# A change to a kernel

A Trainium2 kernel in Tile. Each change is traced through the code before it is run; then its result is given, and at the end why.

## The inputs

The reference program's inputs, by name, type and shape:

~~~text
L0_attn_x: float32 [32, 256, 128]
L0_attn_norm_gamma: float32 [128]
L0_attn_norm_beta: float32 [128]
L0_attn_in_w: float32 [128, 768]
L0_attn_in_b: float32 [768]
L0_attn_conv_w: float32 [256, 1, 3]
L0_attn_conv_b: float32 [256]
L0_attn_A_log: float32 [256, 64]
L0_attn_B_p: float32 [256, 64]
L0_attn_C_p: float32 [256, 64]
L0_attn_D_p: float32 [256]
L0_attn_out_w: float32 [256, 128]
L0_attn_out_b: float32 [128]
L0_ffn_gate_w: float32 [16, 128]
L0_ffn_Wg: float32 [16, 256, 128]
L0_ffn_Wu: float32 [16, 256, 128]
L0_ffn_Wd: float32 [16, 128, 256]
L0_ffn_Ws_g: float32 [256, 128]
L0_ffn_Ws_u: float32 [256, 128]
L0_ffn_Ws_d: float32 [128, 256]
L1_attn_qkv_w: float32 [128, 384]
L1_attn_qkv_b: float32 [384]
L1_attn_gate_w: float32 [128, 128]
L1_attn_gate_b: float32 [128]
L1_attn_ln_g: float32 [128]
L1_attn_ln_b: float32 [128]
L1_ffn_gate_w: float32 [128, 8]
L1_ffn_gate_b: float32 [8]
L1_ffn_w1: float32 [8, 128, 512]
L1_ffn_b1: float32 [8, 512]
L1_ffn_w2: float32 [8, 512, 128]
L1_ffn_b2: float32 [8, 128]
L1_ffn_ws1: float32 [128, 512]
L1_ffn_bs1: float32 [512]
L1_ffn_ws2: float32 [512, 128]
L1_ffn_bs2: float32 [128]
L2_attn_W_dq: float32 [128, 32]
L2_attn_W_uq: float32 [32, 128]
L2_attn_W_dkv: float32 [128, 32]
L2_attn_W_uk: float32 [32, 128]
L2_attn_W_uv: float32 [32, 128]
L2_attn_W_o: float32 [128, 128]
L2_ffn_base_W: float32 [128, 128]
L2_ffn_base_b: float32 [128]
L2_ffn_shared_A: float32 [16, 128]
L2_ffn_shared_B: float32 [128, 16]
L2_ffn_routed_A: float32 [6, 16, 128]
L2_ffn_routed_B: float32 [6, 128, 16]
L2_ffn_router_W: float32 [6, 128]
L2_ffn_router_b: float32 [6]
L3_attn_W_in: float32 [128, 128]
L3_attn_b_in: float32 [128]
L3_attn_W_out: float32 [128, 128]
L3_attn_b_out: float32 [128]
L3_attn_decay: float32 []
L3_attn_mix: float32 []
L3_ffn_in_proj_w: float32 [384, 128]
L3_ffn_in_proj_b: float32 [384]
L3_ffn_out_proj_w: float32 [128, 128]
L3_ffn_out_proj_b: float32 [128]
L3_ffn_ln1_g: float32 [128]
L3_ffn_ln1_b: float32 [128]
L3_ffn_ln2_g: float32 [128]
L3_ffn_ln2_b: float32 [128]
L3_ffn_w_group: float32 [128, 4]
L3_ffn_b_group: float32 [4]
L3_ffn_w_expert: float32 [4, 128, 2]
L3_ffn_b_expert: float32 [4, 2]
L3_ffn_w1: float32 [8, 128, 256]
L3_ffn_b1: float32 [8, 256]
L3_ffn_w2: float32 [8, 256, 128]
L3_ffn_b2: float32 [8, 128]
~~~

## The kernel

This version passes the check below. Parts that the changes do not touch are left out, as marked.

~~~python
import itertools
from contextlib import ExitStack
import numpy as np
import concourse.bass as bass
import concourse.tile as tile
from concourse import mybir
from concourse.masks import make_identity
F32 = mybir.dt.float32
BF16 = mybir.dt.bfloat16
F32R = mybir.dt.float32r
AF = mybir.ActivationFunctionType
ALU = mybir.AluOpType
AX = mybir.AxisListType
PSUM = bass.MemoryType.PSUM
DRAM = bass.MemoryType.DRAM
P = 128
NB, SEQ, D = 32, 256, 128
NT = NB * SEQ // P
NBLK = NT // 4
LN_EPS = 1e-5
NEG = -1e30
class Ctx:
    def __init__(self, tc, ins, es):
        self.tc, self.nc, self.ins = tc, tc.nc, ins
        nc = self.nc
        self.cp = es.enter_context(tc.tile_pool(name="persist", bufs=1))
        cp = self.cp
        self.x = cp.tile([P, NT, D], F32, name="x_sb")
        self.ident = cp.tile([P, P], F32, name="ident")
# ... lines 30 to 38 left out
    def pool(self, es, name, bufs=1, space=None):
        kw = {} if space is None else {"space": space}
        return es.enter_context(self.tc.tile_pool(name=name, bufs=bufs, **kw))
# ... lines 42 to 70 left out
    def split(self, pool, t, m, name):
        nc = self.nc
        shape = list(t.shape)
        hi, mid, out = (pool.tile(shape, BF16, name=f"{n}_{name}") for n in ("hi", "mid", "rows"))
# ... lines 75 to 82 left out
    def norm(self, pool, tag, double=False):
        return Norm(self, pool, tag, double)
    def ln_stats(self, pool, src, tag, double=False):
# ... lines 86 to 89 left out
    def normed(self, out, j, mean, r, src=None):
        src = self.x if src is None else src
        self.nc.vector.tensor_scalar(
            out, src[:, j, :], mean[:, j : j + 1], r[:, j : j + 1], ALU.subtract, ALU.mult
        )
    def transpose4(self, ps, xn):
        for i in range(4):
            self.nc.tensor.transpose(ps[:, i * P : (i + 1) * P], xn[:, i, :], self.ident)
    def block_rows(self, pool, name, n):
        nc = self.nc
        m = pool.tile([P, n], F32, name=name)
        nc.vector.tensor_reduce(
            m, self.ident.rearrange("p (n k) -> p n k", n=n), axis=AX.X, op=ALU.add
        )
        return m
    def softmax(self, pool, out, lg):
        nc = self.nc
        n, k = lg.shape[1:]
        m = pool.tile([P, n], F32, name=f"sm_{n}")
        nc.vector.tensor_reduce(m, lg, axis=AX.X, op=ALU.max)
        nc.vector.tensor_sub(out, lg, m.unsqueeze(2).to_broadcast([P, n, k]))
        nc.scalar.activation(out, out, AF.Exp)
        nc.vector.tensor_reduce(m, out, axis=AX.X, op=ALU.add)
        nc.vector.reciprocal(m, m)
        nc.vector.tensor_mul(out, out, m.unsqueeze(2).to_broadcast([P, n, k]))
    def causal(self, pool, name="tri"):
# ... lines 116 to 118 left out
        nc.gpsimd.affine_select(
            out=m, in_=m, pattern=[[1, P]], compare_op=ALU.is_ge, fill=0.0, base=0,
# ... lines 121 to 123 left out
    def beaten(self, pool, v):
# ... lines 125 to 128 left out
        for at in (0, half):
            part = v[:, at : at + half, :]
            beat = pool.tile([P, half, k, k], F32, name=f"beat{k}")
            nc.gpsimd.memset(beat, 0.0)
            for e in range(k):
                for lo, hi, op in ((0, e, ALU.is_gt), (e + 1, k, ALU.is_ge)):
                    if lo < hi:
                        nc.vector.tensor_tensor(
                            beat[:, :, lo:hi, e],
                            part[:, :, e : e + 1].to_broadcast([P, half, hi - lo]),
                            part[:, :, lo:hi], op,
                        )
            nc.vector.tensor_reduce(m[:, at : at + half, :], beat, axis=AX.X, op=ALU.add)
# ... lines 142 to 146 left out
    def to_channels(self, dst, pp, wk, stats, affine=None):
        nc = self.nc
        for blk in range(NBLK):
            xn = wk.tile([P, 4, D], F32, name="xn")
# ... lines 151 to 153 left out
            self.transpose4(t, xn)
            if affine is None:
                nc.scalar.copy(dst[:, blk, :], t)
            else:
                nc.scalar.activation(
                    dst[:, blk, :], t, AF.Identity, bias=affine[1], scale=affine[0]
# ... lines 160 to 204 stand in the diff
        self.K, self.tag, self.ranks = K, tag, ranks
        self.groups = ranks * NT * P // self.GROUP + self.NE
        self.count = self.groups * self.GROUP
        dram = K.pool(es, tag + "slots", 1, DRAM)
        self.rows = dram.tile([self.count, self.WIDE], F32, name=f"{tag}_rows")
        self.back = dram.tile([self.count + ranks * NT * P, D], F32, name=f"{tag}_back")
    def fill(self, pool):
        nc = self.K.nc
        n = 4
        blank = [pool.tile([P, n, self.WIDE], F32, name=f"blank{i}") for i in range(2)]
        for t in blank:
            nc.gpsimd.memset(t, 0.0)
        rows = self.rows.rearrange("(t p) w -> p t w", p=P)
        for i in range(self.count // P // n):
            t = blank[i % 2]
            nc.gpsimd.iota(
                t[:, :, D], pattern=[[P, n]], base=i * n * P, channel_multiplier=1,
                allow_small_or_imprecise_dtypes=True,
            )
            nc.gpsimd.dma_start(rows[:, i * n : i * n + n, :], t)
    def places(self, pool, psum, picks):
        K, NE, G = self.K, self.NE, self.GROUP
        nc = K.nc
        whole = picks[0]
        for m in picks[1:]:
# ... lines 230 to 237 left out
        nc.gpsimd.affine_select(
            out=first, in_=every, pattern=[[1, P]], compare_op=ALU.is_gt, fill=0.0, base=0,
            channel_multiplier=-1,
        )
        before = psum.tile([P, NE, NT], F32, name="before")
        total = psum.tile([P, NE, NT], F32, name="total")
        nc.tensor.matmul(before, first, taken, start=True, stop=True)
# ... lines 245 to 249 left out
        nc.vector.tensor_tensor_scan(
            sums.rearrange("p e n -> p (e n)"), go_on.rearrange("p e n -> p (e n)"),
            total.rearrange("p e n -> p (e n)"), 0.0, ALU.mult, ALU.add,
# ... lines 253 to 260 left out
        nc.vector.tensor_tensor(
            over, sums[:, :, NT - 1 : NT].to_broadcast([P, NE, most]),
            steps.unsqueeze(1).to_broadcast([P, NE, most]), ALU.is_gt,
        )
        need = pool.tile([P, NE], F32, name="need")
        nc.vector.tensor_reduce(need, over, axis=AX.X, op=ALU.add)
        end = pool.tile([P, NE], F32, name="end")
        nc.vector.tensor_tensor_scan(end, every[:, 0:NE], need, 0.0, ALU.mult, ALU.add)
# ... lines 269 to 296 left out
        nc.vector.tensor_reduce(which, past, axis=AX.X, op=ALU.add)
        return out, which
    def free(self, key, ins):
        self.K.tc.declare_no_dep(ins, group=key, reason="rows that differ")
# ... lines 301 to 311 left out
    def experts(self, w_all, group_of, F, act):
        K, tag = self.K, self.tag
        nc = K.nc
        N, FC = self.GROUP // P, F // P
# ... lines 316 to 318 left out
        with ExitStack() as ps:
# ... lines 320 to 325 left out
            def fetch(g):
                at = nc.vector.value_load(
# ... lines 328 to 338 left out
                xT = gp.tile([P, N * P], F32, name="xT")
                nc.vector.tensor_copy(xT, t)
                state[g] = [w, xs, place, xT]
            def rise(g):
                w, _, _, xT = state[g]
# ... lines 344 to 357 left out
            def fall(g):
                w, xs, place, _, h = state.pop(g)
# ... lines 360 to 381 left out
        K = self.K
# ... lines 383 to 391 left out
    def send_all(self, slots, row, weight):
        nc = self.K.nc
        for i in range(self.ranks):
            for blk in range(NBLK):
# ... lines 396 to 402 left out
                for j in range(4 * blk, 4 * blk + 4):
                    self.send(slots[i], j, row[:, j, :])
def l0_attn(K):
    nc, ins = K.nc, K.ins
    DI, NS, KW = 256, 64, 384
    GC = 4
    with ExitStack() as es:
# ... lines 410 to 414 left out
        sp = K.pool(es, "a0", 1)
        wk = K.pool(es, "a0w", 2)
        tp = K.pool(es, "a0tp", 6)
        dram = K.pool(es, "a0d", 1, DRAM)
        a_t = K.load(sp, "a0_A")
# ... lines 420 to 427 left out
        nc.sync.dma_start(cw, ins["a0_conv_w"].partition_broadcast(P))
# ... lines 429 to 432 left out
        for n in range(3):
            nc.sync.dma_start(cwr[4 * n : 4 * n + 3], ins["a0_conv_w"])
            nc.sync.dma_start(cwr[4 * n + 3 : 4 * n + 4], ins["a0_conv_b"])
            nc.sync.dma_start(inb[4 * n : 4 * n + 3], ins["a0_in_bu"].partition_broadcast(3))
        out_w = K.load(sp, "a0_out_w", ins["a0_out_w"].rearrange("(c p) d -> p c d", p=P), [P, 2, D])
# ... lines 438 to 444 left out
        for n in range(3):
            for row, t in ((0, 0), (2, SEQ - 1)):
                nc.gpsimd.affine_select(
                    out=valid, in_=valid, pattern=[[1, SEQ]], compare_op=ALU.not_equal, fill=0.0,
# ... lines 449 to 451 left out
        es1 = ExitStack()
        kp_pool = K.pool(es1, "a0k", 1)
        kpad = dram.tile([DI, KW], F32, name="kpad")
        y_d = [dram.tile([P, NB, SEQ], F32, name=f"y_d{c}") for c in range(2)]
        E = 16
# ... lines 457 to 468 stand in the diff
            nc.gpsimd.iota(
                back[:, k, :], pattern=[[-step, E]], base=step * (E - 1), channel_multiplier=0,
                allow_small_or_imprecise_dtypes=True,
            )
        nc.vector.tensor_scalar_min(a_t, a_t, 69.0)
        nc.scalar.activation(a_t, a_t, AF.Exp)
        nc.vector.tensor_scalar_mul(a_t, a_t, -1.0)
        nc.vector.scalar_tensor_tensor(b_t, b_t, 0.5, c_t, ALU.mult, ALU.mult)
        room = us[1].rearrange("p c h b -> p (c h b)")
# ... lines 478 to 491 stand in the diff
        def impulse(h):
            kp = pk.tile([P, P // GC, E], F32, name="kp")
            rows = slice(64 * h, 64 * h + 64)
            for q in range(P // GC):
                for i in range(GC):
                    c = GC * q + i
                    nc.tensor.matmul(
                        kp[32 * i : 32 * i + 32, q, :],
                        twice[rows, c].rearrange("p k e -> p (k e)"),
                        waves[0][rows, c, :], start=True, stop=True,
                        tile_position=(64 * h, 32 * i),
                    )
            qs = slice(h * P // GC, (h + 1) * P // GC)
            kk = kp_pool.tile([P, P // GC, E], F32, name=f"kk{h}")
            nc.vector.tensor_copy(kk, kp)
            nc.vector.scalar_tensor_tensor(
                kk[:, :, E - 1], d_m[:, qs], 0.5, kk[:, :, E - 1], ALU.mult, ALU.add
            )
            for i in range(GC):
                dst = bass.AP(
                    kpad.tensor, kpad.offset + (h * P + i) * KW, [[E, E], [GC * KW, P // GC], [1, E]]
                )
                nc.sync.dma_start(dst, kk[32 * i : 32 * i + E])
        norm = K.norm(sp, "a0", double=True)
        r1 = sp.tile([P, NT], F32, name="r1")
        nb = sp.tile([P, NT], F32, name="nb")
        def finish(lo, hi):
            norm.close(lo, hi)
            s = slice(lo, hi)
            nc.vector.tensor_scalar_add(r1[:, s], norm.r[:, s], 1.0)
            nc.vector.scalar_tensor_tensor(
                nb[:, s], norm.mean[:, s], -1.0, norm.r[:, s], ALU.mult, ALU.mult
            )
        norm.take(K.x, 0, 16)
        finish(0, 16)
        wc = sp.tile([P, 3, DI], F32, name="wc")
        nc.vector.tensor_mul(wc, cw, in_w[:, 0:DI].unsqueeze(1).to_broadcast([P, 3, DI]))
# ... lines 529 to 537 left out
        py = K.pool(es, "a0py", 2, PSUM)
# ... lines 539 to 542 left out
        def prepare(blk):
            xn = xw.tile([P, 4, D], F32, name="xn")
            for i in range(4):
                K.normed(xn[:, i, :], blk * 4 + i, norm.mean, norm.r2)
            for j in range(blk * 4, blk * 4 + 4):
                nc.scalar.activation(
                    K.x[:, j, :], K.x[:, j, :], AF.Identity, bias=nb[:, j : j + 1],
                    scale=r1[:, j : j + 1],
# ... lines 551 to 553 left out
            nc.vector.tensor_scalar(
                hT[:, 2 * blk : 2 * blk + 2, 1 : SEQ + 1],
                t.rearrange("p (b s) -> p b s", b=2), gamma, beta, ALU.mult, ALU.add,
# ... lines 557 to 576 left out
        def fetch(c, g):
            for q in range(2):
                c0 = 8 * g + GC * q
                tz = fetched[c, g, q] = tp.tile([P, GC, SEQ], F32, name="tz")
                src = bass.AP(
                    kpad.tensor, kpad.offset + (c * P + c0) * KW, [[1, P], [KW, GC], [1, SEQ]]
                )
                nc.sync.dma_start(tz, src)
        def respond(c, g):
            yp = py.tile([P, 2, SEQ], F32, name="yp")
            for q in range(2):
                tz = fetched.pop((c, g, q))
# ... lines 589 to 597 left out
            ys = wk.tile([P, 2, SEQ], F32, name="ys")
            if g % 2:
                nc.vector.tensor_copy(ys, yp)
            else:
                nc.scalar.copy(ys, yp)
            nc.sync.dma_start(
                y_d[c][8 * g : 8 * g + 8].rearrange("(q i) b t -> (i b) q t", i=GC), ys
# ... lines 605 to 618 stand in the diff
        for blk in range(NBLK):
            project(1, blk)
            if blk + 2 < NBLK:
                fetch(0, blk + 2)
            else:
                fetch(1, blk + 2 - NBLK)
            respond(0, blk)
        es1.close()
# ... lines 627 to 630 left out
        def gate(c, blk):
            yt = yw.tile([P, 2, SEQ], F32, name="yt")
            nc.sync.dma_start(yt, y_d[c][:, 2 * blk : 2 * blk + 2, :])
            rhs = hT[:, 2 * blk : 2 * blk + 2, 1 : SEQ + 1]
            v = pg.tile([P, 512], F32, name="v")
            g = pg.tile([P, 512], F32, name="g")
            at = DI + c * P
            nc.tensor.matmul(v, in_w[:, at : at + P], rhs, start=True, stop=True)
            nc.tensor.matmul(g, in_w[:, at + DI : at + DI + P], rhs, start=True, stop=True)
            sv = gw.tile([P, 512], F32, name="sv")
            th = gw.tile([P, 2, SEQ], F32, name="th")
            nc.scalar.activation(sv, v, AF.Silu, bias=bias_v[:, c : c + 1])
            nc.scalar.activation(
                th.rearrange("p b t -> p (b t)"), g, AF.Tanh, bias=half_g[:, c : c + 1], scale=0.5
            )
            z = gw.tile([P, 512], F32, name="z")
# ... lines 647 to 653 stand in the diff
            if c == 0:
                nc.tensor.matmul(
                    o, ones3, obias.unsqueeze(1).to_broadcast([3, 4, D]), start=True, stop=False
                )
            for i in range(4):
                nc.tensor.matmul(
                    o[:, i, :], z[:, i * P : (i + 1) * P], out_w[:, c, :],
                    start=c > 0, stop=c > 0 or i == 3,
                )
            xb = K.x[:, blk * 4 : blk * 4 + 4, :]
# ... lines 664 to 671 stand in the diff
            for blk in range(NBLK):
                if c == 0:
                    if blk + 2 < NBLK:
                        fetch(1, blk + 2)
                    respond(1, blk)
                z = gate(c, blk)
# ... lines 678 to 681 left out
def l0_ffn(K):
    nc, ins = K.nc, K.ins
    NE, CAP, F = 16, 32, 256
    ES = NE * CAP
    norm = K.norm_of_x
    with ExitStack() as es:
# ... lines 688 to 692 left out
        sp = K.pool(es, "f0", 1)
        gate_w = K.load(sp, "f0_gate_w")
        wsg = K.load(sp, "f0_wsg")
        wsu = K.load(sp, "f0_wsu")
        wsd = K.load(sp, "f0_wsd", ins["f0_wsd"].rearrange("(c p) d -> p c d", p=P), [P, 2, D])
        tab = sp.tile([P, 4, 2, 8, 4], F32, name="tab")
        nmr = sp.tile([P, NT], F32, name="nmr")
        nc.vector.scalar_tensor_tensor(nmr, norm.mean, -1.0, norm.r, ALU.mult, ALU.mult)
        same_e = sp.tile([P, NE], F32, name="same_e")
        nc.vector.tensor_reduce(
            same_e, K.ident.rearrange("p (b e) -> p e b", e=NE), axis=AX.X, op=ALU.add
        )
        sel_b = sp.tile([P, 8, P], BF16, name="sel_b")
        nc.vector.tensor_copy(
            sel_b,
            K.block_rows(sp, "blk8", 8).unsqueeze(2).to_broadcast([P, 8, P]),
# ... lines 709 to 711 left out
        nc.vector.tensor_copy(
            rep,
            K.ident[0:64, 0:64].rearrange("p (k s) -> p k s", k=2).unsqueeze(2)
            .to_broadcast([64, 2, 4, CAP]),
        )
        tok = sp.tile([P, 2], F32, name="tok")
        nc.gpsimd.iota(
            tok, pattern=[[P, 2]], base=0, channel_multiplier=1,
            allow_small_or_imprecise_dtypes=True,
        )
        pos = sp.tile([P, SEQ], F32, name="pos")
        nc.gpsimd.iota(
# ... lines 724 to 729 stand in the diff
            return (
                K.load(ew, "f0_wg", ins["f0_wg"][e]),
                K.load(ew, "f0_wu", ins["f0_wu"][e]),
                K.load(ew, "f0_wd", ins["f0_wd"][e].rearrange("(c p) d -> p c d", p=P), [P, 2, D]),
            )
        experts = [expert(0), expert(1)]
        with ExitStack() as ts:
# ... lines 737 to 778 stand in the diff
                return s
            def choose(q, s):
                vi = wk.tile([P, 2, CAP], F32, name="vi")
                iu = wk.tile([P, CAP], mybir.dt.uint32, name="iu")
                for k in range(CAP // 8):
                    m = vi[:, 1, 8 * k : 8 * k + 8]
                    nc.vector.max(m, s)
                    nc.vector.max_index(iu[:, 8 * k : 8 * k + 8], m, s)
                    if k < CAP // 8 - 1:
                        nxt = wk.tile([P, SEQ], F32, name="s")
                        nc.vector.match_replace(nxt, m, s, -1.0)
                        s = nxt
                nc.vector.tensor_copy(vi[:, 0, :], iu)
                bd = bds[q] = wk.tile([P, NE, CAP], BF16, name="bd")
                nc.vector.tensor_mul(
                    bd, vi[:, 0, :].unsqueeze(1).to_broadcast([P, NE, CAP]),
                    same_e.unsqueeze(2).to_broadcast([P, NE, CAP]),
                )
                return vi
            def table(q, vi):
                vt = pt.tile([P, 512], F32, name="t")
                nc.tensor.transpose(vt[0:64, 0:P], vi.rearrange("p k s -> p (k s)"), K.ident)
                vs = wk.tile([64, P], F32, name="vs")
                nc.vector.tensor_copy(vs, vt[0:64, 0:P])
                o = pt.tile([P, 512], F32, name="t")
                for k in range(2):
                    nc.tensor.matmul(
                        o[:, k * P : (k + 1) * P], rep[:, k].rearrange("p a s -> p (a s)"), vs,
                        start=True, stop=True,
                    )
                own = wk.tile([P, 64, 4], F32, name="own")
                nc.vector.tensor_mul(
                    own, o[:, 0:SEQ].rearrange("p (n a) -> p n a", a=4),
                    own4.unsqueeze(1).to_broadcast([P, 64, 4]),
                )
                nc.vector.tensor_reduce(
                    tab[:, q].rearrange("p k b g -> p (k b g)"), own, axis=AX.X, op=ALU.add
                )
            def shared(blk):
                xT = turned.pop(blk)
                h = wk.tile([P, 2, 512], F32, name="h")
                for c in range(2):
                    g = pg.tile([P, 512], F32, name="g")
                    u = pg.tile([P, 512], F32, name="u")
                    cs = slice(c * P, (c + 1) * P)
                    nc.tensor.matmul(g, wsg[:, cs], xT, start=True, stop=True)
                    nc.tensor.matmul(u, wsu[:, cs], xT, start=True, stop=True)
                    nc.scalar.activation(h[:, c, :], g, AF.Gelu)
                    nc.vector.tensor_mul(h[:, c, :], h[:, c, :], u)
                return h
            def lower(blk, h):
                o = pg.tile([P, 4, D], F32, name="o")
                for i in range(4):
                    for c in range(2):
                        nc.tensor.matmul(
                            o[:, i, :], h[:, c, i * P : (i + 1) * P], wsd[:, c, :],
                            start=c == 0, stop=c == 1,
                        )
                xb = K.x[:, 4 * blk : 4 * blk + 4, :]
                nc.vector.tensor_add(xb, xb, o)
            def pick(b):
                ib = px.tile([P, ES], F32, name="xg")
                nc.tensor.matmul(
# ... lines 842 to 848 stand in the diff
                    )
                return picks
            def take(b, picks):
                xg = px.tile([P, ES], F32, name="xg")
                for h in range(2):
                    nc.tensor.matmul(
                        xg, xn[:, 2 * b + h, :], picks[h], start=h == 0, stop=h == 1
                    )
                nc.scalar.copy(
# ... lines 858 to 892 stand in the diff
            po = K.pool(ps, "f0eo", 2, PSUM)
            late = None
            def lower(e, hb, h):
                wd = experts[e][2]
                xe = xs[:, e // 4, 16 * hb : 16 * hb + 16, e % 4, :]
                o = po.tile([P, 512], F32, name="o")
                for c in range(2):
                    nc.tensor.matmul(o, wd[:, c, :], h[:, c, :], start=c == 0, stop=c == 1)
                nc.vector.tensor_copy(xe, o.rearrange("p (b s) -> p b s", b=16))
            for e in range(NE):
                wg, wu, _ = experts[e]
                for hb in range(2):
# ... lines 905 to 914 left out
                    if late:
                        lower(*late)
                    late = (e, hb, h)
                    if hb == 0 and e + 2 < NE:
                        experts.append(expert(e + 2))
            lower(*late)
        norm = K.next_norm()
        with ExitStack() as ps:
            bw = K.pool(ps, "f0b", 3)
            pt = K.pool(ps, "f0bt", 3, PSUM)
            po = K.pool(ps, "f0bo", 3, PSUM)
            def turn(b):
                t = pt.tile([P, 4, D], F32, name="t")
                put = bw.tile([P, 4, SEQ], F32, name="put")
                for g in range(4):
# ... lines 930 to 942 stand in the diff
                for h in range(2):
                    for g in range(4):
                        nc.tensor.matmul(
                            o[:, h, :], put[:, g, h * P : (h + 1) * P], eo[:, g, :],
                            start=g == 0, stop=g == 3,
                        )
                xb = K.x[:, 2 * b : 2 * b + 2, :]
# ... lines 950 to 957 stand in the diff
                    late.append((b, *turn(b)))
                if 0 < b <= NB:
                    give(*late.pop(0))
                if b > 1:
                    sums(b - 2)
def l1_attn(K):
    nc, ins = K.nc, K.ins
    with ExitStack() as es:
        sp = K.pool(es, "a1", 1)
        wk = K.pool(es, "a1w", 3)
# ... lines 968 to 972 left out
        mean, r2 = K.norm_of_x.mean, K.norm_of_x.r2
        xnT = sp.tile([P, NBLK, 512], F32, name="xnT")
        kg = sp.tile([P, NBLK, 512], F32, name="kg")
# ... lines 976 to 983 left out
        with ExitStack() as ps:
            pp = K.pool(ps, "a1pt", 2, PSUM)
            pk = K.pool(ps, "a1pk", 2, PSUM)
            K.to_channels(xnT, pp, wk, (mean, r2), affine=(gamma, beta))
            for blk in range(NBLK):
# ... lines 989 to 992 left out
                sg = wk.tile([P, 512], F32, name="sg")
                nc.scalar.activation(sg, gp, AF.Sigmoid, bias=bg)
                nc.vector.scalar_tensor_tensor(kg[:, blk, :], kp, bk, sg, ALU.add, ALU.mult)
        with ExitStack() as ps:
# ... lines 997 to 1000 left out
            for blk in range(NBLK):
                qp = pq.tile([P, 512], F32, name="qp")
                nc.tensor.matmul(qp, wq, xnT[:, blk, :], start=True, stop=True)
                q = wk.tile([P, 512], F32, name="q")
                k = wk.tile([P, 512], F32, name="k")
                qr = wk.tile([P, 512], F32, name="qr")
                kb = kg[:, blk, :]
                nc.gpsimd.tensor_scalar_min(k, kb, 0.0)
                nc.vector.tensor_scalar(q, qp, bq, 0.0, ALU.add, ALU.min)
                nc.scalar.activation(k, k, AF.Exp)
                nc.scalar.activation(q, q, AF.Exp)
                nc.scalar.activation(qr, qp, AF.Relu, bias=bq)
                nc.vector.scalar_tensor_tensor(k, kb, 0.0, k, ALU.max, ALU.add)
                nc.gpsimd.tensor_add(q, q, qr)
                vp = pv.tile([P, 4, D], F32, name="vp")
                nc.tensor.matmul(
                    vp, K.ones, bv.unsqueeze(1).to_broadcast([1, 4, D]), start=True, stop=False
# ... lines 1018 to 1024 left out
                for b in range(2):
                    c = b * SEQ
                    at = pa.tile([P, 3, P], F32, name="at")
# ... lines 1028 to 1051 left out
def l1_ffn(K):
    nc, ins = K.nc, K.ins
    NE, F = 8, 512
    FC = F // P
    S = K.slots1
    with ExitStack() as es:
        sp = K.pool(es, "f1", 1)
        gate_w = K.load(sp, "f1_gate_w")
# ... lines 1060 to 1072 left out
        mean, r = K.ln_stats(sp, K.x, "f1")
        group_of = sp.tile([1, S.groups], mybir.dt.int32, name="group_of")
        with ExitStack() as fs:
# ... lines 1076 to 1100 left out
            lg = cp.tile([P, NT, NE], F32, name="lg")
            nc.scalar.copy(lg, lp)
            beaten = K.beaten(cp, lg)
            picks = [cp.tile([P, NT, NE], F32, name=f"pick{i}") for i in range(2)]
# ... lines 1105 to 1121 left out
            slots, which = S.places(cp, pl, picks)
# ... lines 1123 to 1159 left out
HEADS, HD = 16, 8
PAIRS = HEADS // 2
ONE = HD
LEAD = 15
FIRST = 2
RING = 4
TOP = 48
def attention(K, es, tag, rows, wq, wk, wv, qb, kb, wo, bias, dst, causal):
    nc = K.nc
    sp = K.pool(es, tag + "s", 1)
# ... lines 1170 to 1191 left out
    if causal:
        H = P // 2
        pick = sp.tile([P, 2, P], BF16, name="pick")
# ... lines 1195 to 1199 left out
        with ExitStack() as ts:
# ... lines 1201 to 1222 left out
            for k, q in zip(keys, qs):
                for j in range(2):
                    at = H * j + 4 * HD
# ... lines 1226 to 1238 left out
    def turn(b):
        x = rows(b)
        t = pm.tile([P, SEQ], F32, name="m")
        for h in range(2):
            nc.tensor.transpose(t[:, h * P : (h + 1) * P], x[:, h, :], K.ident)
        xT_of[b] = xp.tile([P, SEQ], F32, name="xT")
        nc.scalar.copy(xT_of[b], t)
        if bias is not None:
            y = dst[:, 2 * b : 2 * b + 2, :]
            nc.gpsimd.tensor_add(y, y, bias.unsqueeze(1).to_broadcast([P, 2, D]))
    def project(b):
# ... lines 1250 to 1252 left out
        for i, (bias, to) in enumerate(((qb, qs[b % RING]), (kb, keys[b % RING]))):
            half = [hp.tile([P, SEQ], F32R, name=f"half{n}") for n in range(2)]
            hi, lo = half
# ... lines 1256 to 1272 left out
    def contents(b):
        xT = xT_of.pop(b)
# ... lines 1275 to 1286 left out
        for h, (lo, hi) in enumerate(spans):
# ... lines 1288 to 1313 left out
    def lower(b):
        cut = tops.pop(b)
        t = pm.tile([2 * HEADS, 2, P], F32, name="m")
        for h in range(2):
            nc.tensor.transpose(
                t[:, h, :], cut[:, h].rearrange("q i n -> q (i n)"), K.ident
            )
        row = wp.tile([2 * HEADS, SEQ], F32R, name="row")
        nc.vector.tensor_copy(row, t.rearrange("n h q -> n (h q)"))
        for i in range(2):
            for j in range(2):
                r = i * HEADS + j * PAIRS
                at = 64 * j + TOP + i
                nc.sync.dma_start(
                    qs[b % RING][at : at + 1].bitcast(F32), row[r : r + PAIRS].bitcast(F32)
                )
# ... lines 1330 to 1387 left out
    def step(t):
        b, p = t // PAIRS, t % PAIRS
        now = 0 <= t < total
# ... lines 1391 to 1405 left out
        before = b - 1 if 1 <= b <= NB else None
# ... lines 1407 to 1426 left out
    with K.tc.manual_schedule(engines={nc.tensor.engine, nc.scalar.engine, nc.vector.engine}):
# ... lines 1428 to 1433 left out
def l2_attn(K):
    nc, ins = K.nc, K.ins
    DC = 32
    with ExitStack() as es:
        sp = K.pool(es, "a2", 1)
# ... lines 1439 to 1441 left out
        mean, r = K.ln_stats(sp, K.x, "a2")
# ... lines 1443 to 1466 left out
def l2_ffn(K):
    nc, ins = K.nc, K.ins
    NE, R = 6, 16
    NR = R * (NE + 1)
    with ExitStack() as es:
        sp = K.pool(es, "f2", 1)
        wk = K.pool(es, "f2w", 3)
# ... lines 1474 to 1478 left out
        mean, r = K.ln_stats(sp, K.x, "f2")
        xnT = sp.tile([P, NBLK, 512], F32, name="xnT")
        gate = sp.tile([P, NT, NE], F32, name="gate")
        with ExitStack() as ps:
# ... lines 1483 to 1485 left out
            lg = pl.tile([P, NT, NE], F32, name="lg")
# ... lines 1487 to 1498 left out
        nc.vector.tensor_reduce(den, gate, axis=AX.X, op=ALU.add)
# ... lines 1500 to 1534 left out
def l3_attn(K):
    nc, ins = K.nc, K.ins
    with ExitStack() as es:
        sp = K.pool(es, "a3", 1)
        wk = K.pool(es, "a3w", 3)
# ... lines 1540 to 1544 left out
        mean, r = K.ln_stats(sp, K.x, "a3")
# ... lines 1546 to 1559 left out
        for blk in range(NBLK):
# ... lines 1561 to 1588 left out
def l3_ffn(K):
    nc, ins = K.nc, K.ins
    NG, NE, F = 4, 8, 256
    FC = F // P
    S = K.slots3
    with ExitStack() as es:
        sp = K.pool(es, "f3", 1)
        row = sp.tile([P, NT, S.WIDE], F32, name="y")
        y = row[:, :, 0:D]
        with ExitStack() as ps:
            wp = K.pool(ps, "f3w", 1)
            mean, r = K.ln_stats(wp, K.x, "f3")
# ... lines 1601 to 1608 left out
            wq, wk, wv = qkv[:, 0:P], qkv[:, P : 2 * P], qkv[:, 2 * P :]
# ... lines 1610 to 1625 left out
        sp = K.pool(es, "f3m", 1)
# ... lines 1627 to 1636 left out
        gate_w = K.load(sp, "f3_gate_w")
# ... lines 1638 to 1644 left out
        with ExitStack() as ps:
# ... lines 1646 to 1650 left out
            mean, r = K.ln_stats(gp, y, "f3a")
# ... lines 1652 to 1659 left out
            for blk in range(NBLK):
# ... lines 1661 to 1667 left out
                nc.scalar.copy(yT, t)
                for i in range(4):
                    h, j = (4 * blk + i) // n, (4 * blk + i) % n
                    nc.tensor.matmul(
                        ge[:, h, j, :], yT[:, i * P : (i + 1) * P], gate_w,
                        start=False, stop=j == n - 1,
                    )
            lg = gp.tile([P, NT, NG], F32, name="lg")
            le = gp.tile([P, NT, NE], F32, name="le")
            for h in range(2):
                nc.scalar.copy(lg[:, h * n : (h + 1) * n, :], ge[:, h, :, 0:NG])
                nc.scalar.copy(le[:, h * n : (h + 1) * n, :], ge[:, h, :, NG:])
            le2 = le.rearrange("p n (g e) -> p (n g) e", e=2)
            K.softmax(gp, lg, lg)
            K.softmax(gp, le2, le2)
            top_g, top_e = K.top(gp, lg, 1), K.top(gp, le2, 1)
            pick = gp.tile([P, NT, NE], F32, name="pick")
            nc.vector.tensor_mul(
                pick.rearrange("p n (g e) -> p (n g) e", e=2), top_e,
                top_g.rearrange("p n g -> p (n g)").unsqueeze(2).to_broadcast([P, NT * NG, 2]),
            )
            cmb = gp.tile([P, NT, NE], F32, name="cmb")
            nc.vector.tensor_mul(
                cmb.rearrange("p n (g e) -> p (n g) e", e=2), le2,
                lg.rearrange("p n g -> p (n g)").unsqueeze(2).to_broadcast([P, NT * NG, 2]),
            )
            nc.vector.tensor_mul(cmb, cmb, pick)
            weight = gp.tile([P, 1, NT], F32, name="weight")
            nc.vector.tensor_reduce(weight[:, 0, :], cmb, axis=AX.X, op=ALU.add)
            slots, which = S.places(gp, pl, [pick])
            nc.vector.tensor_scalar(group_of, which, float(LONG), None, ALU.mult)
            S.send_all(slots, row, weight)
            for blk in range(NBLK):
                t = pp.tile([NE, 512], F32, name="t")
                for i in range(4):
                    nc.tensor.transpose(t[:, i * P : (i + 1) * P], cmb[:, 4 * blk + i, :], K.ident)
                cT = cw.tile([NE, 512], F32, name="cT")
                nc.scalar.copy(cT, t)
# ... lines 1706 to 1714 left out
        mean, r = K.ln_stats(sp, y, "f3b")
        for blk in range(NBLK):
            yb = y[:, 4 * blk : 4 * blk + 4, :]
            xb = K.x[:, 4 * blk : 4 * blk + 4, :]
            for j in range(4 * blk, 4 * blk + 4):
                K.normed(y[:, j, :], j, mean, r, src=y)
            affine(yb, 2)
            nc.vector.tensor_add(xb, xb, yb)
STAGES = [l0_attn, l0_ffn, l1_attn, l1_ffn, l2_attn, l2_ffn, l3_attn, l3_ffn]
def build(tc, ins, out, stages=None):
    with ExitStack() as es:
        K = Ctx(tc, ins, es)
        nc = K.nc
        K.slots1 = Slots(K, es, "f1", 2)
# ... lines 1729 to 1739 stand in the diff
                dst[:, i * 8 : i * 8 + 8, :], K.x[:, i * 8 : i * 8 + 8, :]
            )
def layout(i):
    def col(*vs):
        return np.ascontiguousarray(
            np.concatenate([np.asarray(v).reshape(-1, P).T for v in vs], axis=1)
# ... lines 1746 to 1753 left out
    L["a0_D"] = a["D_p"].reshape(-1, 4).T
# ... lines 1755 to 1760 left out
    L["f0_gate_w"] = a["gate_w"].T
# ... lines 1762 to 1765 left out
    L["a1_w"] = np.concatenate([a["qkv_w"], a["gate_w"]], axis=1)
# ... lines 1767 to 1769 left out
    L["f1_gate_w"], L["f1_gate_b"] = a["gate_w"], row(a["gate_b"])
# ... lines 1771 to 1780 left out
    L["a2_up"] = np.concatenate([paired(a["W_uq"]), paired(a["W_uk"]), a["W_uv"]], axis=1)
# ... lines 1782 to 1795 left out
    L["f3_qkv"] = np.concatenate(
        [paired(w[:, :D]), paired(w[:, D : 2 * D]), w[:, 2 * D :]], axis=1
# ... lines 1798 to 1801 left out
    L["f3_gate_w"] = np.concatenate(
        [a["w_group"], a["w_expert"].transpose(1, 0, 2).reshape(D, -1)], axis=1
# ... lines 1804 to 1808 left out
def kernel(**inputs):
# ... lines 1810 to 1813 left out
    ins = {
# ... lines 1815 to 1822 left out
~~~

## The check

Each version is built for the chip and then run in the instruction-level simulator with its race detector on. The run must end, and the outputs must be finite and agree with the reference within bounds. A version can fail by a data race, a semaphore race, a deadlock, NaN or inf, wrong values, a read of memory that it has not written, or a refusal by the build. The simulator fills memory that was never written with NaN and refuses most reads of bytes that still belong to an earlier tile. Tile gives a tile its slot at its first write; tiles of one tag take their slots in the order in which the code first writes them, while other ready work may be reordered; a deadlock over slots is found when the kernel is built.

## Change 1, to the kernel above

~~~diff
--- before.py
+++ after.py
@@ -160,45 +160,48 @@
                 )
 class Norm:
     def __init__(self, K, pool, tag, double):
-        self.nc, self.double = K.nc, double
+        self.nc, self.n = K.nc, 2 if double else 1
         self.st = pool.tile([P, NT, 6], F32, name=f"st_{tag}")
-        names = ["mean", "dif", "m2", "ve", "r", "t"] + (["r2"] if double else [])
-        for n in names:
-            setattr(self, n, pool.tile([P, NT], F32, name=f"{n}_{tag}"))
+        self.mean, self.dif, self.m2 = (
+            pool.tile([P, NT], F32, name=f"{n}_{tag}") for n in ("mean", "dif", "m2")
+        )
+        self.v, self.t, self.u, self.root = (
+            pool.tile([P, self.n, NT], F32, name=f"{n}_{tag}") for n in ("v", "t", "u", "r")
+        )
+        self.r = self.root[:, 0, :]
+        if double:
+            self.r2 = self.root[:, 1, :]
     def take(self, src, lo, hi):
         for j in range(lo, hi):
             self.nc.vector.bn_stats(self.st[:, j, :], src[:, j, :])
-    def rsqrt(self, r, v, t):
-        nc = self.nc
-        ri, ti, vi = (a.bitcast(mybir.dt.int32) for a in (r, t, v))
-        nc.vector.tensor_scalar(ti, vi, 1, None, ALU.logical_shift_right)
-        nc.vector.tensor_scalar(ri, ti, -1.0, float(0x5F3759DF), ALU.mult, ALU.add)
-        for _ in range(3):
-            nc.vector.tensor_mul(t, r, r)
-            nc.vector.tensor_mul(t, t, v)
-            nc.vector.tensor_scalar(t, t, -0.5, 1.5, ALU.mult, ALU.add)
-            nc.vector.tensor_mul(r, r, t)
     def close(self, lo, hi):
         nc = self.nc
         st = self.st[:, lo:hi, :]
-        mean, dif, m2, ve, r, t = (
-            a[:, lo:hi] for a in (self.mean, self.dif, self.m2, self.ve, self.r, self.t)
-        )
+        mean, dif, m2 = (a[:, lo:hi] for a in (self.mean, self.dif, self.m2))
+        v, t, u, r = (a[:, :, lo:hi] for a in (self.v, self.t, self.u, self.root))
         nc.vector.tensor_add(mean, st[:, :, 1], st[:, :, 4])
         nc.vector.tensor_scalar_mul(mean, mean, 0.5)
         nc.vector.tensor_sub(dif, st[:, :, 1], st[:, :, 4])
         nc.vector.tensor_mul(dif, dif, dif)
         nc.vector.tensor_add(m2, st[:, :, 2], st[:, :, 5])
         nc.vector.scalar_tensor_tensor(m2, dif, D / 4.0, m2, ALU.mult, ALU.add)
-        nc.vector.tensor_scalar(ve, m2, 1.0 / D, LN_EPS, ALU.mult, ALU.add)
-        self.rsqrt(r, ve, t)
-        if self.double:
-            r2 = self.r2[:, lo:hi]
-            nc.vector.tensor_mul(ve, r, r)
-            nc.vector.tensor_mul(ve, ve, m2)
-            nc.vector.tensor_scalar(ve, ve, 1.0 / D, LN_EPS, ALU.mult, ALU.add)
-            self.rsqrt(r2, ve, t)
-            nc.vector.tensor_mul(r2, r2, r)
+        nc.vector.tensor_scalar(v[:, 0], m2, 1.0 / D, LN_EPS, ALU.mult, ALU.add)
+        if self.n == 2:
+            nc.vector.tensor_scalar(
+                v[:, 1], m2, (1.0 + LN_EPS) / D, LN_EPS**2, ALU.mult, ALU.add
+            )
+        ri, ti, vi = (a.bitcast(mybir.dt.int32) for a in (r, t, v))
+        nc.vector.tensor_scalar(ti, vi, 1, None, ALU.logical_shift_right)
+        nc.vector.tensor_scalar(ri, ti, -1.0, float(0x5F3759DF), ALU.mult, ALU.add)
+        nc.vector.tensor_mul(t, r, r)
+        nc.vector.tensor_mul(t, t, v)
+        nc.vector.tensor_scalar(u, t, 0.375, -1.25, ALU.mult, ALU.add)
+        nc.vector.tensor_mul(u, u, t)
+        nc.vector.scalar_tensor_tensor(r, u, 1.875, r, ALU.add, ALU.mult)
+        nc.vector.tensor_mul(t, r, r)
+        nc.vector.tensor_mul(t, t, v)
+        nc.vector.tensor_scalar(t, t, -0.5, 1.5, ALU.mult, ALU.add)
+        nc.vector.tensor_mul(r, r, t)
 class Slots:
     GROUP, WIDE, NE = 256, D + 2, 8
     def __init__(self, K, es, tag, ranks):
@@ -457,12 +460,12 @@
         nothing = kp_pool.tile([P, P], F32, name="nothing")
         nc.gpsimd.memset(nothing, 0.0)
         for c in range(2):
-            nc.scalar.dma_start(kpad[c * P : (c + 1) * P, SEQ:], nothing)
+            nc.gpsimd.dma_start(kpad[c * P : (c + 1) * P, SEQ:], nothing)
         d_m = kp_pool.tile([P, DI // GC], F32, name="d_m")
         nc.gpsimd.memset(d_m, 0.0)
         for i in range(GC):
             at = 32 * i + E - 1
-            nc.scalar.dma_start(d_m[at : at + 1, :], ins["a0_D"][i : i + 1, :])
+            nc.gpsimd.dma_start(d_m[at : at + 1, :], ins["a0_D"][i : i + 1, :])
         back = kp_pool.tile([P, 2, E], F32, name="back")
         for k in range(2):
             step = E if k else 1
@@ -478,14 +481,14 @@
         waves = [
             room[:, k * P * E : (k + 1) * P * E].rearrange("p (c e) -> p c e", e=E) for k in range(2)
         ]
-        for k, wave in enumerate(waves):
+        twice = room[:, 2 * P * E :].rearrange("p (c k e) -> p c k e", k=2, e=E)
+        def wave(k):
             nc.vector.tensor_mul(
-                wave, a_t.unsqueeze(2).to_broadcast([P, P, E]),
+                waves[k], a_t.unsqueeze(2).to_broadcast([P, P, E]),
                 back[:, k : k + 1, :].to_broadcast([P, P, E]),
             )
-            nc.scalar.activation(wave, wave, AF.Exp)
-        twice = room[:, 2 * P * E :].rearrange("p (c k e) -> p c k e", k=2, e=E)
-        for k in range(2):
+            nc.scalar.activation(waves[k], waves[k], AF.Exp)
+        def weigh(k):
             nc.vector.tensor_mul(
                 twice[:, :, k, :], waves[1], b_t.unsqueeze(2).to_broadcast([P, P, E])
             )
@@ -605,14 +608,18 @@
             )
         for blk in range(NBLK):
             prepare(blk)
-            if blk in (1, 2):
-                impulse(blk - 1)
             if blk:
                 project(0, blk - 1)
-            if blk + 4 < NBLK:
-                norm.take(K.x, 4 * blk + 16, 4 * blk + 20)
-                if blk % 4 == 3:
-                    finish(4 * blk + 4, 4 * blk + 20)
+            if blk < 6:
+                norm.take(K.x, 8 * blk + 16, 8 * blk + 24)
+            if blk in (1, 5):
+                finish(16 * (blk // 2 + 1), 32 * (blk // 4 + 1))
+            if blk in (6, 7):
+                wave(7 - blk)
+            if blk in (8, 9):
+                weigh(blk - 8)
+            if blk in (11, 12):
+                impulse(blk - 11)
         project(0, NBLK - 1)
         fetch(0, 0)
         fetch(0, 1)
@@ -647,7 +654,7 @@
             nc.vector.scalar_tensor_tensor(
                 z.rearrange("p (b t) -> p b t", b=2), th, 1.0, yt[:, :, ::-1], ALU.add, ALU.mult
             )
-            nc.vector.tensor_add(z, z, sv)
+            (nc.gpsimd if c else nc.vector).tensor_add(z, z, sv)
             return z
         def give(c, blk, z):
             o = po.tile([P, 4, D], F32, name="o")
@@ -664,8 +671,8 @@
             nc.vector.tensor_add(xb, xb, o)
             if c == 1:
                 following.take(K.x, 4 * blk, 4 * blk + 4)
-                if blk % 4 == 3:
-                    following.close(4 * blk - 12, 4 * blk + 4)
+                if blk % 8 == 7:
+                    following.close(4 * blk - 28, 4 * blk + 4)
         following = K.next_norm()
         last = None
         for c in range(2):
@@ -724,6 +731,8 @@
             pos, pattern=[[1, SEQ]], base=0, channel_multiplier=0,
             allow_small_or_imprecise_dtypes=True,
         )
+        for slots in (K.slots1, K.slots3):
+            slots.fill(sp)
         xs = sp.tile([P, 4, NB, 4, CAP], F32, name="xs")
         ew = K.pool(es, "f0e", 3)
         def expert(e):
@@ -737,42 +746,50 @@
             xp = K.pool(ts, "f0x", 1)
             wk = K.pool(ts, "f0w", 2)
             tk = K.pool(ts, "f0t", 6)
+            pw = K.pool(ts, "f0k", 4)
             xn = xp.tile([P, NT, D], F32, name="xn")
             pt = K.pool(ts, "f0pt", 2, PSUM)
             pl = K.pool(ts, "f0pl", 1, PSUM)
             pg = K.pool(ts, "f0pg", 1, PSUM)
             px = K.pool(ts, "f0px", 2, PSUM)
             turned, logits, bds = {}, {}, {}
-            def gate(blk):
+            def even(blk):
                 for j in range(4 * blk, 4 * blk + 4):
                     nc.scalar.activation(
                         xn[:, j, :], K.x[:, j, :], AF.Identity, bias=nmr[:, j : j + 1],
                         scale=norm.r[:, j : j + 1],
                     )
+            def turn(blk):
                 t = pt.tile([P, 512], F32, name="t")
                 K.transpose4(t, xn[:, 4 * blk : 4 * blk + 4, :])
                 xT = turned[blk] = tk.tile([P, 512], F32, name="xT")
                 nc.scalar.copy(xT, t)
+            def gate(blk):
                 q = blk // 4
                 if blk % 4 == 0:
                     logits[q] = pl.tile([P, 2, 8, NE], F32, name="lg")
                 for i in range(4):
                     nc.tensor.matmul(
-                        logits[q][:, i % 2, blk % 4 * 2 + i // 2, :], xT[:, i * P : (i + 1) * P],
-                        gate_w, start=True, stop=True,
+                        logits[q][:, i % 2, blk % 4 * 2 + i // 2, :],
+                        turned[blk][:, i * P : (i + 1) * P], gate_w, start=True, stop=True,
                     )
-            def score(q):
-                sc = wk.tile([P, 2, 8, NE], F32, name="sc")
-                K.softmax(
-                    wk, sc.rearrange("p h b e -> p (h b) e"),
-                    logits.pop(q).rearrange("p h b e -> p (h b) e"),
-                )
-                return sc
-            def turn(sc):
+            def soften(q):
+                lg = logits.pop(q).rearrange("p h b e -> p (h b) e")
+                sc = wk.tile([P, 16, NE], F32, name="sc")
+                m = wk.tile([P, 16], F32, name="m")
+                nc.vector.tensor_reduce(m, lg, axis=AX.X, op=ALU.max)
+                nc.vector.tensor_sub(sc, lg, m.unsqueeze(2).to_broadcast([P, 16, NE]))
+                nc.scalar.activation(sc, sc, AF.Exp)
+                return sc, m
+            def score(sc, m):
+                nc.vector.tensor_reduce(m, sc, axis=AX.X, op=ALU.add)
+                nc.vector.reciprocal(m, m)
+                nc.vector.tensor_mul(sc, sc, m.unsqueeze(2).to_broadcast([P, 16, NE]))
                 t = pt.tile([P, 512], F32, name="t")
                 for h in range(2):
                     nc.tensor.transpose(
-                        t[:, h * P : (h + 1) * P], sc[:, h].rearrange("p b e -> p (b e)"), K.ident
+                        t[:, h * P : (h + 1) * P],
+                        sc[:, 8 * h : 8 * h + 8].rearrange("p b e -> p (b e)"), K.ident,
                     )
                 s = wk.tile([P, SEQ], F32, name="s")
                 nc.vector.tensor_copy(s, t[:, 0:SEQ])
@@ -842,7 +859,7 @@
                     ib, sel_b[:, b % 8, :], bds[b // 8].rearrange("p e s -> p (e s)"),
                     start=True, stop=True,
                 )
-                picks = [wk.tile([P, ES], F32, name=f"pick{h}") for h in range(2)]
+                picks = [pw.tile([P, ES], F32, name=f"pick{h}") for h in range(2)]
                 for h in range(2):
                     nc.vector.tensor_scalar(
                         picks[h], ib, tok[:, h : h + 1], None, ALU.is_equal
@@ -858,35 +875,42 @@
                     xs[:, :, b].rearrange("p g a s -> p g (a s)"),
                     xg.rearrange("p (g n) -> p g n", g=4),
                 )
-            LEAD = 4
-            risen, picked = None, None
-            for blk in range(LEAD):
+            AHEAD = 4
+            for blk in range(AHEAD + 2):
+                even(blk)
+            for blk in range(AHEAD + 1):
+                turn(blk)
+            for blk in range(AHEAD):
                 gate(blk)
-            for blk in range(NBLK + 4):
-                q = blk // 4
-                if blk % 4 == 0 and q < 4:
-                    sc = score(q)
-                if blk < NBLK:
-                    if blk + LEAD < NBLK:
-                        gate(blk + LEAD)
-                    h = shared(blk)
-                    if risen:
-                        lower(*risen)
-                    risen = (blk, h)
-                elif risen:
+            risen, picked = None, []
+            for k in range(NBLK + 5):
+                q = k // 4
+                if k + AHEAD + 1 < NBLK:
+                    turn(k + AHEAD + 1)
+                h = shared(k) if k < NBLK else None
+                if k % 4 == 0 and q < 4:
+                    soft = soften(q)
+                if k + AHEAD < NBLK:
+                    gate(k + AHEAD)
+                if k + AHEAD + 2 < NBLK:
+                    even(k + AHEAD + 2)
+                if risen:
                     lower(*risen)
-                    risen = None
-                if blk % 4 == 1 and q < 4:
-                    vi = choose(q, turn(sc))
-                if blk % 4 == 3 and q < 4:
-                    table(q, vi)
-                for b in range(2 * (blk - 4), 2 * (blk - 4) + 2):
-                    if b >= 0:
-                        p = pick(b)
-                        if picked:
-                            take(*picked)
-                        picked = (b, p)
-            take(*picked)
+                risen = (k, h) if h is not None else None
+                now = []
+                if 4 <= k < NBLK + 4:
+                    for b in (2 * k - 8, 2 * k - 7):
+                        now.append((b, pick(b)))
+                for p in picked:
+                    take(*p)
+                picked = now
+                if q < 4:
+                    if k % 4 == 1:
+                        s = score(*soft)
+                    if k % 4 == 2:
+                        vi = choose(q, s)
+                    if k % 4 == 3:
+                        table(q, vi)
         with ExitStack() as ps:
             hw = K.pool(ps, "f0h", 2)
             pg = K.pool(ps, "f0eg", 3, PSUM)
@@ -930,13 +954,14 @@
                     nc.tensor.transpose(
                         t[:, g, :], xs[:, g, b].rearrange("p a s -> p (a s)"), K.ident
                     )
+                at, score = (tab[:, b // 8, k, b % 8, :] for k in range(2))
+                nc.vector.tensor_tensor(
+                    put, pos.unsqueeze(1).to_broadcast([P, 4, SEQ]),
+                    at.unsqueeze(2).to_broadcast([P, 4, SEQ]), ALU.is_equal,
+                )
+                eo = bw.tile([P, 4, D], F32, name="eo")
                 for g in range(4):
-                    nc.vector.tensor_scalar(
-                        put[:, g, :], pos, tab[:, b // 8, 0, b % 8, g : g + 1],
-                        tab[:, b // 8, 1, b % 8, g : g + 1], ALU.is_equal, ALU.mult,
-                    )
-                eo = bw.tile([P, 4, D], F32, name="eo")
-                nc.scalar.copy(eo, t)
+                    nc.scalar.activation(eo[:, g, :], t[:, g, :], AF.Copy, scale=score[:, g : g + 1])
                 return put, eo
             def give(b, put, eo):
                 o = po.tile([P, 2, D], F32, name="o")
@@ -950,8 +975,8 @@
                 nc.vector.tensor_add(xb, xb, o)
             def sums(b):
                 norm.take(K.x, 2 * b, 2 * b + 2)
-                if b % 8 == 7:
-                    norm.close(2 * b - 14, 2 * b + 2)
+                if b % 16 == 15:
+                    norm.close(2 * b - 30, 2 * b + 2)
             late = []
             for b in range(NB + 2):
                 if b < NB:
@@ -1729,11 +1754,6 @@
         K.slots3 = Slots(K, es, "f3", 1)
         for f in STAGES if stages is None else stages:
             f(K)
-            if f is l0_attn:
-                with ExitStack() as fs:
-                    pool = K.pool(fs, "fill", 1)
-                    K.slots1.fill(pool)
-                    K.slots3.fill(pool)
         dst = out.rearrange("(j p) d -> p j d", p=P)
         for i in range(8):
             (nc.sync if i % 2 == 0 else nc.scalar).dma_start(
~~~

### Trace

1. The hunks, in order.
   - `Norm`: `v`, `t`, `u`, `root` become `[P, n, NT]`. Both roots run together: a cubic step, then one Newton step.
   - l0_attn DMAs: the `kpad` zeros and `d_m` rows move from the scalar queue to the gpsimd queue.
   - `wave`, `weigh`, `impulse`: split up and placed at blocks 6-7, 8-9 and 11-12. `norm.take` and `finish` run in new chunks.
   - `gate` (l0_attn): the `z` add goes to gpsimd for c = 1. `following.close` covers 32 columns.
   - l0_ffn: `fill(sp)` is called twice. Pool `f0k` has bufs 4. `even`, `turn`, `gate`, `soften`, `score` follow a new pipeline.
   - Expert return: `put` holds only the comparison, and the score goes into `eo` as a scale. `norm.close` covers 32 columns.
   - `build`: the old fill block is removed.

2. Norm arithmetic. With y the seed and t = y²v, the code forms u = (0.375t − 1.25)t, then r = (u + 1.875)·y. That is y(15 − 10t + 3t²)/8, the cubic step for an inverse root. A seed error near 3.4% gives about 2.5·e³, near 1e-4, and the Newton step squares that to about 1.5e-8. Accuracy holds.

3. The double root. Before, r2 = r·rsqrt(r²·m2/D + eps). With s = m2/D and r² = 1/(s+eps), the product is 1/sqrt(s + eps·(s+eps)) = 1/sqrt(s(1+eps) + eps²). The new `v[:, 1]` is m2·(1+eps)/D + eps², the same value. Very small s stays positive through eps² = 1e-10. `self.r` and `self.r2` are `[P, NT]` views, so `norm.r[:, s]` and `norm.r2` index as before. Is the old attribute `ve` read elsewhere? The printed readers use `mean`, `r`, `r2` only.

4. Norm operands. `a[:, :, lo:hi]` on `[P, n, NT]` gives three dims, fine for VectorE. The integer seed is ti = vi >> 1, then ti·(−1) + 0x5F3759DF in fp32, as in the old `rsqrt`. For n = 1, `v[:, 0]` is the only plane and it is written. `r`, `t`, `u` are written before they are read.

5. Which columns does `finish` close, and when? Before the loop: take 0..16, `finish(0, 16)`. Trips blk 0..5 take 16..24, 24..32, 32..40, 40..48, 48..56, 56..64. At blk 1, `finish(16·(0+1), 32·(0+1))` = (16, 32), with 16..32 taken. At blk 5, `finish(16·(2+1), 32·(1+1))` = (48, 64). Columns 32..48 are then never closed. The arithmetic: 5 // 2 = 2, so lo = 48. Checking the intended lo of 32: it would need 16·2, while 16·(blk//2+1) gives 16·(2+1) = 48.

6. Is 32..48 closed elsewhere? NT = 32·256/128 = 64, NBLK = 16. `prepare(blk)` reads columns 4·blk..4·blk+3 of `norm.mean`, `norm.r2`, `nb`, `r1`. Blocks 8..11 read 32..47. The only printed calls of `finish` are `finish(0, 16)` and the one in the loop. The only calls on this `norm` in the loop are `take` and `finish`; the former code closed (16, 32), (32, 48), (48, 64) at blk 3, 7, 11. Left-out lines 529-537 precede the loop, and 539-542 and 551-576 lie around the helpers; statistics for 32..48 do not exist before blk 2 and 3, and nothing printed closes them there.

7. What do those reads find? `mean`, `root`, `r1`, `nb` are fresh tiles in `sp`, and no memset of them is printed. `K.normed(xn[:, i, :], 32, norm.mean, norm.r2)` at blk 8 takes `mean[:, 32:33]` as a pointer scalar whose bytes nothing wrote. The simulator fills unwritten memory with NaN, and a read of memory that the version has not written can fail it. The first reader is the `tensor_scalar` in `prepare(8)`. Tile's dependencies can find no writer, so nothing orders it.

8. Is `take` ahead of `prepare`'s in-place x update? At blk 0..5, `take` touches columns 16 and up while `prepare` has changed 0..23 by blk 5; at blk 5 take covers 56..63. At blk 1, take covers 24..31 and prepare changed 0..7. No statistic reads altered rows.

9. Wave order. Blk 6 calls `wave(1)`, blk 7 `wave(0)`; `weigh(0)`, `weigh(1)` at 8, 9 read `waves[1]` written at 6. `impulse(0)` and `(1)` at 11, 12 read `twice` and `waves[0]`, both written. `fetch(0, 0)` comes after the loop, so `kpad` is written first, including the zeros through the gpsimd queue, whose DMA may carry a same-dtype copy.

10. gpsimd `z` add: `z` and `sv` are SBUF tiles from `gw`, so PSUM is not touched. `following.close(4·blk − 28, 4·blk + 4)` gives (0, 32) at blk 7 and (32, 64) at blk 15: complete. In `sums`, b = 15 gives (0, 32), b = 31 gives (32, 64): complete.

11. l0_ffn pipeline. Prologue: `even` 0..5, `turn` 0..4, `gate` 0..3. At k = 0: turn(5), shared(0) pops turned[0], soften(0) after gates 0..3, gate(4), even(6). xn for turn(5) came from even(5). At k = 3, turn(8), gate(7); at k = 4, soften(1) after gates 4..7, then gate(8) allocates the next `lg` with bufs 1 after `lg` 1's readers are coded. `tk` has 6 slots: after turn(5), xT 0..5 live; turn(6) at k = 1 needs slot 0, whose last reader is shared(0). That closes.

12. Picks: `f0k` with bufs 4 holds two b's per trip; at trip k, four tiles from trip k−1 are taken after the new four are written. The `is_equal` writes come first: names `pick0` and `pick1` are separate tags of 4 slots each, so b 0, 1 use two and b 2, 3 use two. It closes. `bds` comes from choose at k%4 == 2, before pick at k = 4. The last `picked` (k = 19) is taken at k = 20.

13. Expert return. put·score·eo becomes put·(eo·score), with score a per-partition scale by g, matching the partition contracted in the matmul. `AF.Copy` with a pointer scale of `[P, 1]` is legal per the Trainium skill's ScalarE page, which gives scale as immediate or pointer operand. Fill in `sp`: two calls reuse `blank0`, `blank1` at bufs 1; the second set waits for the first's DMAs. Space cannot be totalled from the print.

14. Forecast: steps 5 to 7 outrank the rest. The gap is met on every schedule in `prepare(8)`, as a read of `mean` columns 32..35 never written. It should fail as a read of unwritten memory; NaN surfacing in the values is the alternative description.

Verdict before the run: it reads memory that it has not written, or goes out of bounds (chance of passing: 4 in 100).

### Result

The version read memory that it had not written, or went out of bounds.

~~~text
RuntimeError: Attempt to read data for sbuf tensor mean_a0_180 (id: 44) accessed memory that's uninitialized
~~~

## Trying a fix

Steps 5 to 7 found this fault: `mean_a0_180` is the tile `mean` of the norm with tag `a0`, read in `prepare(8)` without a writer. The repair has to start the second chunk at 32; `blk // 4` gives 16 at blk 1 and 32 at blk 5.

~~~diff
--- before.py
+++ after.py
@@ -614,5 +614,5 @@
                 norm.take(K.x, 8 * blk + 16, 8 * blk + 24)
             if blk in (1, 5):
-                finish(16 * (blk // 2 + 1), 32 * (blk // 4 + 1))
+                finish(16 * (blk // 4 + 1), 32 * (blk // 4 + 1))
             if blk in (6, 7):
                 wave(7 - blk)
~~~

The calls now close 0..16, 16..32 and 32..64, each after its `take` calls, and `prepare(8)` comes after blk 5. No tile is added, and the failing version already built, so space and slots hold. The widest slice is 32 columns. What remains is a fault hidden behind this read, in `weigh`, the moved fill or the new expert pipeline; the printed order of those looks sound. Chance of passing: 87 in 100.

The patched version passed the check.

The pass confirms that the one changed bound ends the read of unwritten bytes and that the printed order of calls holds in the simulator; the patched version was not run on a chip. The value that is 16 at blk 1 and 32 at blk 5 is `16 * (blk // 4 + 1)`; `blk // 4` itself, which the text before the run names, is 0 and 1. The patch cures the fault. It gives up nothing of the change: the statistics are still closed in two calls in the loop, at blocks 1 and 5. No hunk was tested alone, so the moved `wave`, `weigh`, `impulse` and fills are not proven singly.

## Why change 1 failed

The deciding rule comes from the code and the check: every column read as a scalar must lie in a range closed earlier. Before the change, the loop closed (16, 32), (32, 48) and (48, 64), so with `finish(0, 16)` no column was left out. A chip would be harmed too: by the code, blocks 8 to 11 would normalise and rescale `K.x` with whatever bytes lay there (not run).

The trace in hindsight. Steps 5 to 7 decided it and hold: the ranges, the gap from 32 to 47, and `prepare(8)` as first reader. Step 6 rested partly on left-out lines around the helpers. The patched version changes only the first argument of `finish`, so in the simulator the remaining doubts close as well: the moved `wave`, `weigh` and `impulse` calls, the pipeline of l0_ffn, the fills, and the space that step 13 could not total. For the chip that settles nothing.

To carry over. When a loop that closes statistics in chunks is given new chunk bounds by integer division, evaluate the bounds at each trip that calls it and check that the ranges together cover every column read later.
